# A change to a kernel

A Trainium2 kernel in raw Bass. Each change is traced through the code before it is run; then its result is given, and at the end why.

## The inputs

From the reference program:

~~~python
kernel_name = 'mk_flamingo_gated_d1_seqx_r4_56dd21'
~~~

The reference program's inputs, by name, type and shape:

~~~text
x: float32 [4, 512, 256]
ctx_768: float32 [4, 1601, 192]
g_xattn: float32 [1]
g_ffn: float32 [1]
L0_xattn_Wq: float32 [256, 256]
L0_xattn_bq: float32 [256]
L0_xattn_Wk: float32 [192, 256]
L0_xattn_bk: float32 [256]
L0_xattn_Wv: float32 [192, 256]
L0_xattn_bv: float32 [256]
L0_xattn_W1: float32 [256, 512]
L0_xattn_b1: float32 [512]
L0_xattn_W2: float32 [512, 256]
L0_xattn_b2: float32 [256]
L0_ffn_Wg_s: float32 [512, 256]
L0_ffn_Wu_s: float32 [512, 256]
L0_ffn_Wd_s: float32 [256, 512]
L0_ffn_Wg: float32 [8, 512, 256]
L0_ffn_Wu: float32 [8, 512, 256]
L0_ffn_Wd: float32 [8, 256, 512]
L0_ffn_Wr: float32 [8, 256]
L0_ffn_rb: float32 [8]
~~~

## The kernel

This version passes the check below. Parts that the changes do not touch are left out, as marked.

~~~python
from contextlib import ExitStack
import numpy as np
import concourse.bass as bass
from concourse import mybir
ALU = mybir.AluOpType
ACT = mybir.ActivationFunctionType
AX = mybir.AxisListType
F32 = mybir.dt.float32
F32R = mybir.dt.float32r
I32 = mybir.dt.int32
U32 = mybir.dt.uint32
P = 128
B, N, D = 4, 512, 256
M, C = 1601, 192
H, HD = 16, 16
F1 = 512
E = 8
DMA_RING = 4096
EPS = 1e-5
SCALE = HD ** -0.5
NT = N // P
TT = B * NT
MT = (M + P - 1) // P
MP = 1604
KCH = MP // 4
VJOBS = (MT + 1) // 2
SCH = 402
UNITS = B * H // 4
# ... lines 29 to 32 left out
NXB = 4
NYG = 4
EARLY = 10
GATHER_ORDER = list(range(EARLY, TT)) + list(range(EARLY))
LAST = slice(TT - NT, TT)
AT_LOGITS, AT_RANKS = 1, 2
STK = 3 * HD
# ... lines 40 to 46 stand in the diff
    if i < EARLY:
        return i
    return i - NBLK if i >= EARLY + NBLK else None
# ... lines 50 to 104 stand in the diff
            return whole.enter_context(nc.sbuf_tensor(name, shape, F32))
        x1 = kept("x1", [P, TT, D])
        stats, mv = kept("stats", [P, TT, 6]), kept("mv", [P, TT, 2])
# ... lines 108 to 113 left out
        cold = kept("cold", [P, 2 * MP])
        xn2 = parts[:, 0:TT * D].rearrange("p (t d) -> p t d", d=D)
        xn2T = parts[:, TT * D:2 * TT * D].rearrange("p (k n) -> p k n", k=2)
# ... lines 117 to 123 left out
def load_expert(sp, I, e, gu, down, done):
    for k in range(2):
        rows = slice(k * P, (k + 1) * P)
        sp.dma_start(gu[:, k, 0:F2], I["WgT"][e, rows, :]).then_inc(done, 16)
        sp.dma_start(gu[:, k, F2:2 * F2], I["WuT"][e, rows, :]).then_inc(done, 16)
    sp.dma_start(down, I["WdT"][e].rearrange("(k p) n -> p k n", p=P)).then_inc(done, 16)
def rstd_on_pool(nc, pool, tiles, mv, veps, rstd, power, ready, at, done, before):
    n = tiles.stop - tiles.start
    pool.wait_ge(ready, at)
    nc.gpsimd.tensor_scalar(veps[:, tiles], mv[:, tiles, 1], EPS, None, ALU.add).then_inc(done, 1)
    pool.wait_ge(done, before + 1)
    nc.gpsimd.tensor_tensor(rstd[:, tiles], veps[:, tiles], power[:, 0:n], ALU.pow).then_inc(done, 1)
# ... lines 136 to 170 stand in the diff
        kc = parts[:, 4 * N:4 * (N + MP)].rearrange("p (t c n) -> p t c n", t=2, c=2).bitcast(F32R)
        vp = sb("vp", [P, 2, MT, H, VW])
        kst = [sb(f"kst{i}", [P, 2, MP], F32R) for i in range(NKB)]
        qst = [sb(f"qst{i}", [P, 2, N], F32R) for i in range(NKB)]
        zeros = sb("zeros", [P, D])
        mpart = sb("mpart", [P, 4, NT, 4])
        mx = sb("mx", [P, 4, NT])
        mneg = sb("mneg", [16, P], F32R)
        probs = sb("probs", [P, NPB, 4, N])
        osb = sb("osb", [P, N])
        rden = sb("rden", [P, NT, 4])
        rspread = sb("rspread", [P, NT, 4, 32])
        on = sb("on", [P, 2, N])
        onc = sb("onc", [P, 2, N])
        h1 = sb("h1", [P, F1 // P, N])
        ytmp = sb("ytmp", [P, NT, D])
# ... lines 187 to 192 stand in the diff
        tanh_done = sem("tanh_done")
# ... lines 194 to 200 stand in the diff
        mx_ready = sem("mx_ready")
        st_full, exp_done, pv_done, pv_free = sem("st_full"), sem("exp_done"), sem("pv_done"), sem("pv_free")
        xn2_ready = sem("xn2_ready")
        ws_loaded = sem("ws_loaded")
# ... lines 205 to 211 stand in the diff
            def load_x(b):
                sp.dma_start(x1[:, b * NT:(b + 1) * NT, :],
# ... lines 214 to 237 stand in the diff
                    loaded = stack_loaded[u % NKB][p]
# ... lines 239 to 252 stand in the diff
                                 mneg[NT * h:NT * (h + 1), :].bitcast(F32)).then_inc(row_loaded[u % NKB], 16)
            sp.wait_ge(pool_ready, 5)
            sp.dma_start(xg_dram.rearrange("(j p) d -> p j d", p=P),
                         zeros[:, None, :].to_broadcast([P, NBLK, D])).then_inc(zeroed, 16)
            load_stacks(0)
            load_stacks(1)
            load_rows(0)
            load_ctx(1)
            for u in range(UNITS):
                b, hg = divmod(u, 4)
                if u + 2 < UNITS:
                    load_stacks(u + 2)
                if u > 0:
                    pack(u - 1)
                if u + 1 < UNITS:
                    load_rows(u + 1)
# ... lines 269 to 275 stand in the diff
            sp.wait_ge(ws_loaded, 80)
        @block.gpsimd
        def _(pool):
            nc.gpsimd.memset(power[:], -0.5)
            nc.gpsimd.memset(ident[:], 0.0).then_inc(pool_ready, 1)
            nc.gpsimd.memset(sel[:], 0.0).then_inc(pool_ready, 1)
            pool.wait_ge(pool_ready, 2)
            nc.gpsimd.affine_select(out=ident[:], in_=ident[:], compare_op=ALU.not_equal, fill=1.0, base=0,
                                    pattern=[[-1, P]], channel_multiplier=1).then_inc(pool_ready, 1)
            nc.gpsimd.affine_select(out=sel[:], in_=sel[:], compare_op=ALU.not_equal, fill=1.0, base=-HD,
                                    pattern=[[-32, 4]], channel_multiplier=1).then_inc(pool_ready, 1)
            nc.gpsimd.memset(zeros[:], 0.0)
            nc.gpsimd.memset(vp[:, :, :, :, HD:VW].rearrange("p c m h o -> p (c m h) o"), 1.0)
            for i in range(NKB):
                last = nc.gpsimd.memset(kst[i][:].bitcast(F32), 1.0)
            last.then_inc(pool_ready, 1)
# ... lines 292 to 296 left out
            for u in range(UNITS):
                if u % 4 == 1 and u // 4 + 2 < B:
                    make_rstd(u // 4 + 2)
# ... lines 300 to 317 stand in the diff
                             (b2[:], I["b2"].partition_broadcast(P)),
                             (gates[:, 0:1], I["g_xattn"].partition_broadcast(P)),
                             (gates[:, 1:2], I["g_ffn"].partition_broadcast(P)),
                             (wr[:], I["WrT"].rearrange("(k p) e -> p k e", p=P)),
                             (rb[:], I["rb"].partition_broadcast(P))):
                act.dma_start(dst, src).then_inc(w_loaded, 16)
            act.wait_ge(qk_loaded, 16 * QK_LOADS)
# ... lines 325 to 375 stand in the diff
                    pe.wait_ge(xn_ready, NT * (b + 1))
                    for t in range(NT):
# ... lines 378 to 384 stand in the diff
                elif kind == "K":
                    _, b, dt, q = job
                    pe.wait_ge(ctx_loaded, 64 * (b + 1))
                    for k, (w, c) in enumerate(((wk0, c0), (wk1, c1))):
                        last = nc.tensor.matmul(slot[:, 0:KCH], w[:, dt * P:(dt + 1) * P],
                                                c[:, q * KCH:(q + 1) * KCH], start=(k == 0), stop=(k == 1))
                elif kind == "V":
                    _, b, g = job
                    if (b, g) == (0, 0):
                        pe.wait_ge(w_loaded, 16 * W_LOADS)
                    for mt in range(2 * g, min(2 * g + 2, MT)):
                        w, i = key_rows(mt), mt % 2
# ... lines 397 to 410 stand in the diff
                elif kind == "SUM":
                    pe.wait_ge(pv_free, job[1] + 2)
                    for t in range(NT):
                        last = nc.tensor.matmul(slot[:, 4 * t:4 * t + 4], osb[:, t * P:(t + 1) * P],
                                                sel[:], start=True, stop=True)
                elif kind == "DIV":
# ... lines 417 to 421 left out
                elif kind == "XT2":
                    _, b, k = job
                    pe.wait_ge(xn2_ready, NT * (b + 1))
                    for t in range(NT):
                        last = nc.tensor.transpose(slot[:, t * P:(t + 1) * P],
# ... lines 427 to 433 stand in the diff
                            last = nc.tensor.matmul(slot[:, t * E:(t + 1) * E], xn2T[:, k, at:at + P],
                                                    wr[:, k, :], start=(k == 0), stop=(k == 1))
                elif kind == "W1":
                    _, b, f = job
                    for half in range(2):
                        pe.wait_ge(packed[half], 64 * 2 * (b + 1))
                    for k in range(2):
                        last = nc.tensor.matmul(slot, w1[:, k, f * P:(f + 1) * P], onc[:, k, :],
# ... lines 442 to 463 stand in the diff
                b, hg = divmod(u, 4)
# ... lines 465 to 496 stand in the diff
            parts = [0]
            def own(ins):
# ... lines 499 to 504 stand in the diff
                for i in range(b * NT, (b + 1) * NT):
                    last = nc.vector.bn_stats(stats[:, i, :], x1[:, i, :])
                own(last)
                for i in range(b * NT, (b + 1) * NT):
                    last = nc.vector.bn_aggr(mv[:, i, :], stats[:, i, :])
                last.then_inc(var_ready, 1)
            statistics(0)
# ... lines 512 to 517 stand in the diff
                                            ALU.subtract, ALU.mult).then_inc(xn_ready, 1)
            def second_norm():
# ... lines 520 to 527 left out
                for u in range(UNITS - NKB, UNITS):
                    for loaded in stack_loaded[u % NKB]:
                        dve.wait_ge(loaded, STACK_LOADS * (u // NKB + 1))
                dve.wait_ge(rstd_ready, 2 * B + 2)
# ... lines 532 to 629 stand in the diff
    with ExitStack() as ctx:
        def sb(name, shape, dt=F32):
            return ctx.enter_context(nc.sbuf_tensor(name, shape, dt))
        def sem(name):
            return ctx.enter_context(nc.semaphore(name))
# ... lines 635 to 665 left out
        w_e = [sem(f"w_e{e}") for e in range(E)]
        consts = sem("consts")
        ln = sem("ln")
        sq = sem("sq")
        xn2_ready, turned, xn2T_ready = sem("xn2_ready"), sem("turned"), sem("xn2T_ready")
        logits_full, logits_ready, exp_ready = sem("logits_full"), sem("logits_ready"), sem("exp_ready")
        owner_ready = sem("owner_ready")
        cnt_ready, rank_full, slots_ready = sem("cnt_ready"), sem("rank_full"), sem("slots_ready")
        step = sem("step")
        scattered = sem("scattered")
        gu_full, silu_done, h_ready = sem("gu_full"), sem("silu_done"), sem("h_ready")
        ht_full, ht_copied, y_full, y_out = sem("ht_full"), sem("ht_copied"), sem("y_full"), sem("y_out")
        t_full, xt_ready = sem("t_full"), sem("xt_ready")
        xb_loaded = [sem(f"xb_loaded{i}") for i in range(NXB)]
        y_stored = [sem(f"y_stored{i}") for i in range(NXB)]
        gathered = [sem(f"gathered{i}") for i in range(NYG)]
        combined, out_done = sem("combined"), sem("out_stored")
# ... lines 683 to 685 left out
        def _(sp):
            for e in range(E):
                load_expert(sp, I, e, wgu[:, e], wd[:, e], w_e[e])
            def load_block(r):
                if r >= NXB:
                    sp.wait_ge(t_full, r - NXB + 1)
                sp.dma_start(xb[:, r % NXB, :], xg_dram[r * P:(r + 1) * P, :]).then_inc(xb_loaded[r % NXB], 16)
            sp.wait_ge(scattered, 16 * 2 * TT)
            for r in range(NXB - 1):
                load_block(r)
            for r in range(NBLK):
                if r + NXB - 1 < NBLK:
                    load_block(r + NXB - 1)
                sp.wait_ge(y_out, EARLY + r + 1)
                sp.dma_start(yg_dram[r * P:(r + 1) * P, :], ysb[:, r % NXB, :]).then_inc(y_stored[r % NXB], 16)
            for n, t in enumerate(GATHER_ORDER[TT - EARLY:]):
                sp.wait_ge(combined, TT - EARLY + n + 1)
                sp.dma_start(O["out"][t // NT, (t % NT) * P:(t % NT + 1) * P, :], x1[:, t, :]).then_inc(out_done, 16)
            for n, t in enumerate(range(EARLY, TT)):
                sp.wait_ge(y_out, EARLY + NBLK + n + 1)
                sp.dma_start(O["out"][t // NT, (t % NT) * P:(t % NT + 1) * P, :], x1[:, t, :]).then_inc(out_done, 16)
            sp.wait_ge(out_done, 16 * TT)
        @block.gpsimd
        def _(pool):
# ... lines 710 to 732 left out
        def _(act):
# ... lines 734 to 738 left out
            def take_ht(i):
# ... lines 740 to 742 left out
                nc.scalar.activation(hT[:, i % 2].rearrange("p k n -> p (k n)"), ht_ps[:, i % 2, :],
                                     ACT.Copy).then_inc(ht_copied, 1)
            for i in range(JOBS + 1):
# ... lines 746 to 749 left out
                if i == AT_LOGITS:
                    act.wait_ge(logits_ready, 1)
                    nc.scalar.activation(prob[:], logit[:], ACT.Exp, scale=-1.0).then_inc(exp_ready, 1)
        @block.tensor
        def _(pe):
# ... lines 755 to 769 left out
            def ranks():
# ... lines 771 to 773 left out
                at, n = TT * E, TT * E
# ... lines 775 to 837 left out
        def _(dve):
# ... lines 839 to 883 left out
            def make_slots():
# ... lines 885 to 887 left out
                src, reach = 0, 1
                while reach < TT:
# ... lines 890 to 892 left out
                    src, reach = 1 - src, 2 * reach
# ... lines 894 to 922 left out
            def take_y(i):
# ... lines 924 to 930 left out
                if t is not None:
                    dst = acc[:, t, :]
                else:
                    dst = ysb[:, r % NXB, :]
# ... lines 935 to 950 left out
            for i in range(JOBS + 2):
# ... lines 952 to 961 left out
                if i >= late:
                    steps = TT - EARLY
# ... lines 964 to 967 left out
def score_at(q):
    return q * SCH if q < 3 else MP - SCH
# ... lines 970 to 1003 left out
~~~

## The check

Each version is built for the chip and then run in the instruction-level simulator with its race detector on. The run must end, and the outputs must be finite and agree with the reference within bounds. A version can fail by a data race, a semaphore race, a deadlock, NaN or inf, wrong values, a read of memory that it has not written, or a refusal by the build. The simulator fills memory that was never written with NaN and refuses most reads of bytes that still belong to an earlier tile. The race detector takes semaphore waits and drains, with what follows from them, as order. Queue order serves between TensorE's matmuls and transposes, except in the row-tile case below; on another engine it does not order a compute instruction's write after an earlier compute instruction's read, whatever the distance. It also counts as data races, when nothing orders them, two engines on one PSUM bank and 32-partition quadrant, reads included; two matmuls from different row tiles of one tiling mode into one bank and quadrant; and two Pool instructions in which different Q7 cores both read or both write the same 16 partitions, the cores being counted from each operand's start partition. A wait on an engine's compute instruction covers its earlier compute instructions. Most reads of SBUF or PSUM bytes last written under another tensor's name are refused, padding included.

## Change 1, to the kernel above

~~~diff
--- before.py
+++ after.py
@@ -40,7 +40,8 @@
 NKB = 3
 NPB = 2
 LEAD = 3
-NSLOT = 4
+NS = 3
+NW = 4
 NST = 3
 VW = HD + 1
 def tile_of(i):
@@ -50,55 +51,56 @@
 def key_rows(mt):
     return min(P, M - mt * P)
 def schedule():
-    def proj(b):
-        return ([("XT", b, dt) for dt in range(2)] + [("Q", b, dt) for dt in range(2)],
-                [("K", b, dt, q) for dt in range(2) for q in range(4)],
-                [("V", b, g) for g in range(VJOBS)])
     def scores(u):
-        return [("S", u, 2 * p + j, t, q) for p in range(2) for t in range(NT) for q in range(4) for j in range(2)]
-    qj, k, v = proj(0)
-    prologue = k + qj + v + scores(0) + [("MX", 0)]
-    jobs = [[] for _ in range(UNITS * MT)]
+        return [("S", u, p, t, q) for p in range(2) for t in range(NT) for q in range(4)]
+    def x_jobs(b):
+        return [("XT", b, dt) for dt in range(2)], [("Q", b, dt) for dt in range(2)]
+    def k_jobs(b):
+        return [("K", b, dt, q) for dt in range(2) for q in range(4)]
+    def v_jobs(b):
+        return [("V", b, g) for g in range(VJOBS)]
+    chunks = [[] for _ in range(UNITS * MT)]
+    early = scores(0)
     for u in range(1, UNITS):
-        chunks, start = scores(u), MT * (u - 1) - LEAD
-        for n, chunk in enumerate(chunks):
-            at = start + n * MT // len(chunks)
+        start = MT * (u - 1) - LEAD
+        for n, chunk in enumerate(scores(u)):
+            at = start + n * MT // len(scores(u))
             if at < 0:
-                prologue.append(chunk)
+                early.append(chunk)
             else:
-                jobs[at].append(chunk)
-        jobs[start + MT].append(("MX", u))
+                chunks[at].append(chunk)
+    others = [[] for _ in range(UNITS * MT)]
     for u in range(UNITS):
         b, hg = divmod(u, 4)
-        extra = {}
+        at = {mt: others[MT * u + mt] for mt in range(MT)}
         if u > 0:
-            extra[1], extra[2] = [("SUM", u - 1)], [("DIV", u - 1)]
+            at[2].append(("SUM", u - 1))
+            at[4].append(("DIV", u - 1))
+        if u + 1 < UNITS:
+            at[MT - LEAD].append(("MX", u + 1))
+        if hg == 0 and b > 0:
+            for f, mt in enumerate((7, 8, 9, 11)):
+                at[mt].append(("W1", b - 1, f))
+            at[12].append(("W2", b - 1, 0))
+        if hg == 1 and b > 0:
+            at[0].append(("W2", b - 1, 1))
+        if hg == 1 and b + 1 < B:
+            xt, q = x_jobs(b + 1)
+            for mt, job in zip((1, 3, 5, 6, 7, 8, 9, 11, 12), xt + q + k_jobs(b + 1)):
+                at[mt].append(job)
+        if hg == 2 and b + 1 < B:
+            for mt, job in zip((0, 1, 3, 5, 6, 7, 8, 9, 11, 12), k_jobs(b + 1)[5:] + v_jobs(b + 1)):
+                at[mt].append(job)
         if u == UNITS - 1:
             for n in range(B - 1):
-                extra[7 + 2 * n] = [("XT2", n, 0), ("XT2", n, 1)]
-                extra[8 + 2 * n] = [("LG", n)]
-        if hg == 0 and b > 0:
-            for f in range(F1 // P):
-                extra[5 + f] = [("W1", b - 1, f)]
-            extra[10], extra[11] = [("W2", b - 1, 0)], [("W2", b - 1, 1)]
-        if b + 1 < B:
-            qj, k, v = proj(b + 1)
-            if hg == 1:
-                extra[3], extra[5], extra[6] = qj[0:2], qj[2:3], qj[3:4]
-                for n in range(5):
-                    extra[8 + n] = k[n:n + 1]
-            if hg == 2:
-                extra[0] = k[5:6]
-                extra[1], extra[3] = extra[1] + k[6:7], k[7:8]
-                for n in range(VJOBS):
-                    extra[4 + n] = v[n:n + 1]
-        for mt, more in extra.items():
-            jobs[MT * u + mt] += more
-    steps = [(m // MT, m % MT, sorted(jobs[m], key=lambda job: job[0] != "S")) for m in range(UNITS * MT)]
+                for mt, job in zip((3 * n + 5, 3 * n + 6, 3 * n + 7), (("XT2", n, 0), ("XT2", n, 1), ("LG", n))):
+                    at[min(mt, MT - 1)].append(job)
+    xt, q = x_jobs(0)
+    first = k_jobs(0) + xt + q + v_jobs(0)
     b = B - 1
-    epilogue = ([("SUM", UNITS - 1), ("DIV", UNITS - 1)] + [("W1", b, f) for f in range(F1 // P)] +
-                [("W2", b, 0), ("W2", b, 1)])
-    return prologue, steps, epilogue
+    last = ([("SUM", UNITS - 1), ("DIV", UNITS - 1)] + [("W1", b, f) for f in range(F1 // P)] +
+            [("W2", b, 0), ("W2", b, 1)])
+    return first, early, [(m // MT, m % MT, chunks[m], others[m]) for m in range(UNITS * MT)], last
 def build(nc, I, O):
     with ExitStack() as whole:
         def kept(name, shape):
@@ -136,35 +138,45 @@
 def attention(nc, I, x1, stats, mv, veps, power, rstd, tg, ident, xg_dram,
               parts, cold, shared):
     xn2, xn2T, wgu_s, wd_s, wr, rb, logit = shared
-    prologue, steps, epilogue = schedule()
-    order = list(prologue)
-    for _, _, jobs in steps:
-        order += jobs
-    order += epilogue
-    slot_of = {job: n for n, job in enumerate(order)}
+    first, early, steps, last_jobs = schedule()
+    order = first + [("MX", 0)] + [job for _, _, _, jobs in steps for job in jobs] + last_jobs
+    place = {job: n for n, job in enumerate(order)}
+    inner = range(len(first) + 1, len(order) - len(last_jobs))
+    def bank(n):
+        return 0 if n in inner else n % NW
+    before_in_bank = {}
+    held = {}
+    for n in range(len(order)):
+        if bank(n) in held:
+            before_in_bank[n] = order[held[bank(n)]]
+        held[bank(n)] = n
+    by_act = [job for job in order if job[0] in ("XT", "V", "W1")]
+    by_dve = [job for job in order if job[0] not in ("XT", "V", "W1")]
     leading = [job for job in order if job[0] in ("Q", "K")]
-    def hi_count(job):
-        return leading.index(job) + 1
+    freed = {job: n + 1 for jobs in (by_act, by_dve) for n, job in enumerate(jobs)}
+    hi_count = {job: n + 1 for n, job in enumerate(leading)}
+    pairs = early + [pair for _, _, chunk, _ in steps for pair in chunk]
+    pair_at = {pair: n for n, pair in enumerate(pairs)}
     def count(job):
-        return slot_of[job] + 1
+        return place[job] + 1
     with ExitStack() as ctx:
         def sb(name, shape, dt=F32):
             return ctx.enter_context(nc.sbuf_tensor(name, shape, dt))
         def sem(name):
             return ctx.enter_context(nc.semaphore(name))
-        ring = ctx.enter_context(nc.psum_tensor("ring", [P, NSLOT, 512], F32))
-        st_ps = ctx.enter_context(nc.psum_tensor("st_ps", [P, NST, 512], F32))
+        s_ps = ctx.enter_context(nc.psum_tensor("s_ps", [P, NS, 512], F32))
+        work = ctx.enter_context(nc.psum_tensor("work", [P, NW, 512], F32))
         pv_ps = ctx.enter_context(nc.psum_tensor("pv_ps", [P, 512], F32))
         gates = sb("gates", [P, 2])
         sel = sb("sel", [P, 4])
         wq = sb("wq", [P, 2, D])
-        wk0, wk1 = sb("wk0", [P, D]), sb("wk1", [C - P, D])
-        wv0, wv1 = sb("wv0", [P, D]), sb("wv1", [C - P, D])
+        wk0, wk1 = sb("wk0", [P, D]), sb("wk1", [P, D])
+        wv0, wv1 = sb("wv0", [P, D]), sb("wv1", [P, D])
         bq, bk, b1 = sb("bq", [P, 2]), sb("bk", [P, 2]), sb("b1", [P, F1 // P])
-        bv, b2 = sb("bv", [P, D]), sb("b2", [P, D])
+        b2 = sb("b2", [P, D])
         w1 = sb("w1", [P, 2, F1])
         w2 = sb("w2", [P, F1 // P, D])
-        c0, c1 = cold[:, 0:MP], cold[0:C - P, MP:2 * MP]
+        c0, c1 = cold[:, 0:MP], cold[:, MP:2 * MP]
         xn = sb("xn", [P, NT, D])
         xnT = sb("xnT", [P, 2, N])
         qc = parts[:, 0:4 * N].rearrange("p (t c n) -> p t c n", t=2, c=2).bitcast(F32R)
@@ -187,6 +199,7 @@
         x_loaded, w_loaded = [sem(f"x_loaded{b}") for b in range(B)], sem("w_loaded")
         qk_loaded = sem("qk_loaded")
         ctx_loaded = sem("ctx_loaded")
+        padded = sem("padded")
         packed = [sem("packed0"), sem("packed1")]
         pool_ready = sem("pool_ready")
         var_ready, rstd_ready = sem("var_ready"), sem("rstd_ready")
@@ -194,7 +207,8 @@
         spread_ready = sem("spread_ready")
         hi_ready = sem("hi_ready")
         xn_ready = sem("xn_ready")
-        ring_full, ring_free = sem("ring_full"), sem("ring_free")
+        s_full, s_free = sem("s_full"), sem("s_free")
+        job_full, free_act, free_dve = sem("job_full"), sem("free_act"), sem("free_dve")
         dve_part = sem("dve_part")
         stack_loaded = [[sem(f"stack_loaded{i}_{p}") for p in range(2)] for i in range(NKB)]
         row_loaded = [sem(f"row_loaded{i}") for i in range(NKB)]
@@ -205,7 +219,7 @@
         x1_ready = sem("x1_ready")
         zeroed = sem("zeroed")
         QK_LOADS, W_LOADS = 5, 11
-        STACK_LOADS = 16 * 2 * 6
+        STACK_LOADS = 16 * 2 * 4
         block = ctx.enter_context(nc.Block())
         @block.sync
         def _(sp):
@@ -214,24 +228,24 @@
                              I["x"][b].rearrange("(t p) d -> p t d", p=P)).then_inc(x_loaded[b], 16)
             def load_ctx(b):
                 if b > 0:
-                    sp.wait_ge(ring_full, count(("V", b - 1, VJOBS - 1)))
+                    sp.wait_ge(job_full, count(("V", b - 1, VJOBS - 1)))
                 for dst, r0, r1 in ((c0, 0, P), (c1, P, C)):
-                    sp.dma_start(dst[:, 0:M], I["ctxT"][b, r0:r1, :]).then_inc(ctx_loaded, 16)
-                    sp.dma_start(dst[:, M:MP], I["ctxT"][b, r0:r1, 2 * M - MP:M]).then_inc(ctx_loaded, 16)
+                    sp.dma_start(dst[0:r1 - r0, 0:M], I["ctxT"][b, r0:r1, :]).then_inc(ctx_loaded, 16)
+                    sp.dma_start(dst[0:r1 - r0, M:MP], I["ctxT"][b, r0:r1, 2 * M - MP:M]).then_inc(ctx_loaded, 16)
             load_ctx(0)
             for b in range(B):
                 load_x(b)
             def pack(u):
-                sp.wait_ge(ring_free, count(("DIV", u)))
+                sp.wait_ge(free_dve, freed["DIV", u])
                 b, hg = divmod(u, 4)
                 if hg == 0 and b > 0:
-                    sp.wait_ge(ring_full, count(("W1", b - 1, F1 // P - 1)))
+                    sp.wait_ge(job_full, count(("W1", b - 1, F1 // P - 1)))
                 for h in range(4):
                     at = 64 * (hg % 2) + HD * h
                     sp.dma_start(onc[at:at + HD, hg // 2, :], on[32 * h:32 * h + HD, u % 2, :]).then_inc(packed[u % 2], 16)
             def load_stacks(u):
                 b, hg = divmod(u, 4)
-                sp.wait_ge(ring_free, max(count(("K", b, 1, 3)), count(("Q", b, 1))))
+                sp.wait_ge(free_dve, max(freed["K", b, 1, 3], freed["Q", b, 1]))
                 if u >= NKB:
                     sp.wait_ge(st_full, 4 * MT * (u - NKB + 1))
                 for p in range(2):
@@ -239,14 +253,17 @@
                     for j in range(2):
                         head = 4 * hg + 2 * p + j
                         dt, r = head // 8, HD * (head % 8)
-                        for g, (qpart, kpart) in enumerate(((0, 0), (0, 1), (1, 0))):
-                            at = 64 * j + HD * g
-                            sp.dma_start(kst[u % NKB][at:at + HD, p, :].bitcast(F32),
-                                         kc[r:r + HD, dt, kpart, :].bitcast(F32)).then_inc(loaded, 16)
-                            sp.dma_start(qst[u % NKB][at:at + HD, p, :].bitcast(F32),
-                                         qc[r:r + HD, dt, qpart, :].bitcast(F32)).then_inc(loaded, 16)
+                        both, third = slice(64 * j, 64 * j + 2 * HD), slice(64 * j + 2 * HD, 64 * j + STK)
+                        sp.dma_start(kst[u % NKB][both, p, :].bitcast(F32),
+                                     kc[r:r + HD, dt].bitcast(F32)).then_inc(loaded, 16)
+                        sp.dma_start(qst[u % NKB][both, p, :].bitcast(F32),
+                                     qc[r:r + HD, dt, 0:1, :].to_broadcast([HD, 2, N]).bitcast(F32)).then_inc(loaded, 16)
+                        sp.dma_start(kst[u % NKB][third, p, :].bitcast(F32),
+                                     kc[r:r + HD, dt, 0, :].bitcast(F32)).then_inc(loaded, 16)
+                        sp.dma_start(qst[u % NKB][third, p, :].bitcast(F32),
+                                     qc[r:r + HD, dt, 1, :].bitcast(F32)).then_inc(loaded, 16)
             def load_rows(u):
-                sp.wait_ge(ring_free, count(("MX", u)))
+                sp.wait_ge(free_dve, freed["MX", u])
                 for h in range(4):
                     at = 64 * (h % 2) + STK
                     sp.dma_start(qst[u % NKB][at:at + 1, h // 2, :].rearrange("o (t n) -> o t n", n=P).bitcast(F32),
@@ -269,7 +286,7 @@
                 if hg == 2 and b + 2 < B:
                     load_ctx(b + 2)
                 if u == UNITS - 2:
-                    sp.wait_ge(ring_full, count(("V", B - 1, VJOBS - 1)))
+                    sp.wait_ge(job_full, count(("V", B - 1, VJOBS - 1)))
                     load_expert(sp, I, E, wgu_s, wd_s, ws_loaded)
             pack(UNITS - 1)
             sp.wait_ge(zeroed, 16)
@@ -300,18 +317,19 @@
                 if u == UNITS - 1:
                     rstd_on_pool(nc, pool, slice(0, TT - NT), mv, veps, rstd, power, var_ready, B + 1,
                                  rstd_ready, 2 * B)
-                pool.wait_ge(ring_free, count(("SUM", u)))
+                pool.wait_ge(free_dve, freed["SUM", u])
                 nc.gpsimd.tensor_copy(rspread[:], rden[:, :, :, None].to_broadcast([P, NT, 4, 32])
                                       ).then_inc(spread_ready, 1)
         @block.scalar
         def _(act):
-            for dst, src in ((wk0[:], I["Wk"][0:P, :]), (wk1[:], I["Wk"][P:C, :]),
+            for dst, src in ((wk0[:], I["Wk"][0:P, :]), (wk1[0:C - P, :], I["Wk"][P:C, :]),
                              (bk[:], I["bk"]),
                              (wq[:], I["Wq"].rearrange("(k p) n -> p k n", p=P)),
                              (bq[:], I["bq"])):
                 act.dma_start(dst, src).then_inc(qk_loaded, 16)
-            for dst, src in ((wv0[:], I["Wv"][0:P, :]), (wv1[:], I["Wv"][P:C, :]),
-                             (bv[:], I["bv"].partition_broadcast(P)),
+            act.wait_ge(padded, 2)
+            for dst, src in ((wv0[:], I["Wv"][0:P, :]), (wv1[0:C - P, :], I["Wv"][P:C, :]),
+                             (wv1[C - P:C - P + 1, :], I["bv"].partition_broadcast(1)),
                              (w1[:], I["W1"].rearrange("(k p) n -> p k n", p=P)),
                              (w2[:], I["W2"].rearrange("(k p) n -> p k n", p=P)),
                              (b1[:], I["b1"]),
@@ -325,51 +343,78 @@
             def take_pv(u):
                 act.wait_ge(pv_done, MT * (u + 1))
                 if u > 0:
-                    act.wait_ge(ring_free, count(("DIV", u - 1)))
+                    act.wait_ge(free_dve, freed["DIV", u - 1])
                 nc.scalar.activation(osb[:], pv_ps[:], ACT.Copy).then_inc(pv_free, 1)
-            def take_hi(job):
-                if job[0] not in ("Q", "K"):
-                    return
-                b = job[1]
-                dt = job[2]
-                if job[0] == "Q" and dt == 0 and b > 0:
-                    u = 4 * b - 1
-                    for loaded in stack_loaded[u % NKB]:
-                        act.wait_ge(loaded, STACK_LOADS * (u // NKB + 1))
-                act.wait_ge(ring_full, count(job))
-                slot = ring[:, slot_of[job] % NSLOT]
-                if job[0] == "Q":
-                    last = nc.scalar.activation(qc[:, dt, 0, :], slot, ACT.Identity, bias=bq[:, dt:dt + 1])
-                else:
-                    q = job[3]
-                    last = nc.scalar.activation(kc[:, dt, 0, q * KCH:(q + 1) * KCH], slot[:, 0:KCH], ACT.Identity,
-                                                bias=bk[:, dt:dt + 1])
-                last.then_inc(hi_ready, 1)
-            for job in prologue:
-                take_hi(job)
+            def take(job):
+                kind, b = job[0], job[1]
+                slot = work[:, bank(place[job])]
+                if kind == "Q":
+                    dt = job[2]
+                    if dt == 0 and b > 0:
+                        u = 4 * b - 1
+                        for loaded in stack_loaded[u % NKB]:
+                            act.wait_ge(loaded, STACK_LOADS * (u // NKB + 1))
+                    act.wait_ge(job_full, count(job))
+                    nc.scalar.activation(qc[:, dt, 0, :], slot, ACT.Identity, bias=bq[:, dt:dt + 1]
+                                         ).then_inc(hi_ready, 1)
+                elif kind == "K":
+                    _, b, dt, q = job
+                    act.wait_ge(job_full, count(job))
+                    nc.scalar.activation(kc[:, dt, 0, q * KCH:(q + 1) * KCH], slot[:, 0:KCH], ACT.Identity,
+                                         bias=bk[:, dt:dt + 1]).then_inc(hi_ready, 1)
+                elif kind == "XT":
+                    if b > 0:
+                        act.wait_ge(job_full, count(("Q", b - 1, 1)))
+                    act.wait_ge(job_full, count(job))
+                    nc.scalar.activation(xnT[:, job[2], :], slot, ACT.Copy).then_inc(free_act, 1)
+                elif kind == "V":
+                    _, b, g = job
+                    mts = min(2, MT - 2 * g)
+                    w = key_rows(2 * g + mts - 1)
+                    if b >= 2 and g == 0:
+                        act.wait_ge(pv_done, 4 * MT * (b - 1))
+                    act.wait_ge(job_full, count(job))
+                    nc.scalar.activation(vp[0:w, b % 2, 2 * g:2 * g + mts, :, 0:HD],
+                                         slot[0:w, 0:mts * D].rearrange("p (m h d) -> p m h d", h=H, d=HD), ACT.Copy
+                                         ).then_inc(free_act, 1)
+                elif kind == "W1":
+                    f = job[2]
+                    if b > 0:
+                        act.wait_ge(job_full, count(("W2", b - 1, 1)))
+                    act.wait_ge(job_full, count(job))
+                    nc.scalar.activation(h1[:, f, :], slot, ACT.Relu, bias=b1[:, f:f + 1]).then_inc(free_act, 1)
+            for job in first:
+                take(job)
             act.wait_ge(w_loaded, 16 * W_LOADS)
             nc.scalar.activation(tg[:], gates[:], ACT.Tanh).then_inc(tanh_done, 1)
-            for u in range(UNITS):
-                for mt in range(MT):
-                    w, m = key_rows(mt), MT * u + mt
-                    for h in range(4):
-                        act.wait_ge(st_full, 4 * m + h + 1)
-                        if h == 0 and m >= NPB:
-                            act.wait_ge(pv_done, m - NPB + 1)
-                        nc.scalar.activation(probs[0:w, m % NPB, h, :], st_ps[0:w, (4 * m + h) % NST, :], ACT.Exp,
-                                             scale=SCALE).then_inc(exp_done, 1)
-                    if mt == 0 and u > 0:
-                        take_pv(u - 1)
-                    for job in steps[m][2]:
-                        take_hi(job)
+            for u, mt, _, jobs in steps:
+                w, m = key_rows(mt), MT * u + mt
+                for h in range(4):
+                    act.wait_ge(st_full, 4 * m + h + 1)
+                    if h == 0 and m >= NPB:
+                        act.wait_ge(pv_done, m - NPB + 1)
+                    nc.scalar.activation(probs[0:w, m % NPB, h, :], work[0:w, 1 + (4 * m + h) % NST, :], ACT.Exp,
+                                         scale=SCALE).then_inc(exp_done, 1)
+                    if h == 1:
+                        for job in jobs:
+                            take(job)
+                if mt == 0 and u > 0:
+                    take_pv(u - 1)
             take_pv(UNITS - 1)
+            for job in last_jobs:
+                take(job)
         @block.tensor
         def _(pe):
+            def free_bank(job):
+                if job in by_act:
+                    pe.wait_ge(free_act, freed[job])
+                else:
+                    pe.wait_ge(free_dve, freed[job])
             def do(job):
-                n = slot_of[job]
-                slot = ring[:, n % NSLOT]
-                if n >= NSLOT:
-                    pe.wait_ge(ring_free, n - NSLOT + 1)
+                n = place[job]
+                slot = work[:, bank(n)]
+                if n in before_in_bank:
+                    free_bank(before_in_bank[n])
                 kind = job[0]
                 if kind == "XT":
                     _, b, dt = job
@@ -378,7 +423,7 @@
                         last = nc.tensor.transpose(slot[:, t * P:(t + 1) * P], xn[:, t, dt * P:(dt + 1) * P], ident[:])
                 elif kind == "Q":
                     _, b, dt = job
-                    pe.wait_ge(ring_free, count(("XT", b, 1)))
+                    pe.wait_ge(free_act, freed["XT", b, 1])
                     for k in range(2):
                         last = nc.tensor.matmul(slot, wq[:, k, dt * P:(dt + 1) * P], xnT[:, k, :],
                                                 start=(k == 0), stop=(k == 1))
@@ -397,14 +442,6 @@
                         for k, (c, wv) in enumerate(((c0, wv0), (c1, wv1))):
                             last = nc.tensor.matmul(slot[0:w, i * D:(i + 1) * D], c[:, mt * P:mt * P + w], wv[:, :],
                                                     start=(k == 0), stop=(k == 1))
-                elif kind == "S":
-                    _, u, h, t, q = job
-                    if h % 2 == 0 and (t, q) == (0, 0):
-                        pe.wait_ge(stack_loaded[u % NKB][h // 2], STACK_LOADS * (u // NKB + 1))
-                    at = 64 * (h % 2)
-                    last = nc.tensor.matmul(slot[:, 0:SCH], qst[u % NKB][at:at + STK, h // 2, t * P:(t + 1) * P],
-                                            kst[u % NKB][at:at + STK, h // 2, score_at(q):score_at(q) + SCH],
-                                            start=True, stop=True)
                 elif kind == "MX":
                     pe.wait_ge(mx_ready, job[1] + 1)
                     last = nc.tensor.transpose(slot[0:16, 0:P], mx[:].rearrange("p h t -> p (h t)"), ident[:])
@@ -427,7 +464,7 @@
                                                    xn2[:, b * NT + t, k * P:(k + 1) * P], ident[:])
                 elif kind == "LG":
                     b = job[1]
-                    pe.wait_ge(ring_free, count(("XT2", b, 1)))
+                    pe.wait_ge(free_dve, freed["XT2", b, 1])
                     for t in range(NT):
                         at = (b * NT + t) * P
                         for k in range(2):
@@ -442,22 +479,33 @@
                                                 start=(k == 0), stop=(k == 1))
                 elif kind == "W2":
                     _, b, half = job
-                    pe.wait_ge(ring_free, count(("W1", b, F1 // P - 1)))
+                    pe.wait_ge(free_act, freed["W1", b, F1 // P - 1])
                     for i in range(2):
                         t = 2 * half + i
                         for k in range(F1 // P):
                             last = nc.tensor.matmul(slot[:, i * D:(i + 1) * D], h1[:, k, t * P:(t + 1) * P],
                                                     w2[:, k, :], start=(k == 0), stop=(k == F1 // P - 1))
-                last.then_inc(ring_full, 1)
+                last.then_inc(job_full, 1)
+            def score(pair):
+                _, u, p, t, q = pair
+                if (t, q) == (0, 0):
+                    pe.wait_ge(stack_loaded[u % NKB][p], STACK_LOADS * (u // NKB + 1))
+                for j in range(2):
+                    n = 2 * pair_at[pair] + j
+                    rows = slice(64 * j, 64 * j + STK)
+                    if n >= NS:
+                        pe.wait_ge(s_free, n - NS + 1)
+                    nc.tensor.matmul(s_ps[:, n % NS, 0:SCH], qst[u % NKB][rows, p, t * P:(t + 1) * P],
+                                     kst[u % NKB][rows, p, score_at(q):score_at(q) + SCH],
+                                     start=True, stop=True).then_inc(s_full, 1)
             def st(u, mt, h):
                 w, idx = key_rows(mt), 4 * (MT * u + mt) + h
                 if mt == 0 and h == 0:
                     pe.wait_ge(row_loaded[u % NKB], 64 * (u // NKB + 1))
                 if idx >= NST:
                     pe.wait_ge(exp_done, idx - NST + 1)
-                at = 64 * (h % 2)
-                rows = slice(at, at + STK + 1)
-                nc.tensor.matmul(st_ps[0:w, idx % NST, :], kst[u % NKB][rows, h // 2, mt * P:mt * P + w],
+                rows = slice(64 * (h % 2), 64 * (h % 2) + STK + 1)
+                nc.tensor.matmul(work[0:w, 1 + idx % NST, :], kst[u % NKB][rows, h // 2, mt * P:mt * P + w],
                                  qst[u % NKB][rows, h // 2, :], start=True, stop=True).then_inc(st_full, 1)
             def pv(m):
                 u, mt = divmod(m, MT)
@@ -465,32 +513,39 @@
                 w = key_rows(mt)
                 pe.wait_ge(exp_done, 4 * (m + 1))
                 if mt == 0:
-                    pe.wait_ge(ring_free, count(("V", b, VJOBS - 1)))
+                    pe.wait_ge(free_act, freed["V", b, VJOBS - 1])
                     pe.wait_ge(pv_free, u + 1)
                 for h in range(4):
                     last = nc.tensor.matmul(pv_ps[32 * h:32 * h + VW, :], vp[0:w, b % 2, mt, 4 * hg + h, :],
                                             probs[0:w, m % NPB, h, :], start=(mt == 0), stop=(mt == MT - 1))
                 last.then_inc(pv_done, 1)
             pe.wait_ge(pool_ready, 4)
+            pe.wait_ge(padded, 3)
             pe.wait_ge(qk_loaded, 16 * QK_LOADS)
-            for job in prologue:
+            for job in first:
                 do(job)
-            for u, mt, jobs in steps:
-                chunks = [job for job in jobs if job[0] == "S"]
-                others = [job for job in jobs if job[0] != "S"]
-                for p in range(2):
-                    for job in chunks[2 * p:2 * p + 2]:
-                        do(job)
-                    for j in range(2):
-                        st(u, mt, 2 * p + j)
-                for job in chunks[4:]:
+            for pair in early[:2 * 16]:
+                score(pair)
+            do(("MX", 0))
+            for pair in early[2 * 16:]:
+                score(pair)
+            pe.wait_ge(free_dve, freed["MX", 0])
+            pe.wait_ge(free_act, freed["V", 0, VJOBS - 1])
+            for u, mt, chunk, jobs in steps:
+                for pair in chunk[0:1]:
+                    score(pair)
+                for h in range(2):
+                    st(u, mt, h)
+                for job in jobs:
                     do(job)
+                for pair in chunk[1:]:
+                    score(pair)
+                for h in range(2, 4):
+                    st(u, mt, h)
                 if MT * u + mt > 0:
                     pv(MT * u + mt - 1)
-                for job in others:
-                    do(job)
             pv(MT * UNITS - 1)
-            for job in epilogue:
+            for job in last_jobs:
                 do(job)
         @block.vector
         def _(dve):
@@ -499,6 +554,9 @@
                 parts[0] += 1
                 ins.then_inc(dve_part, 1)
                 dve.wait_ge(dve_part, parts[0])
+            nc.vector.memset(wk1[64:P, :], 0.0).then_inc(padded, 1)
+            nc.vector.memset(wv1[64:P, :], 0.0).then_inc(padded, 1)
+            nc.vector.memset(c1[64:P, :], 1.0).then_inc(padded, 1)
             nc.vector.memset(pv_ps[:], 0.0).then_inc(pv_free, 1)
             def statistics(b):
                 dve.wait_ge(x_loaded[b], 16)
@@ -512,6 +570,8 @@
             dve.wait_ge(qk_loaded, 16 * QK_LOADS)
             def normalise(b):
                 dve.wait_ge(rstd_ready, 2 * b + 2)
+                if b > 0:
+                    dve.wait_ge(job_full, count(("XT", b - 1, 1)))
                 for t in range(NT):
                     i = b * NT + t
                     nc.vector.tensor_scalar(xn[:, t, :], x1[:, i, :], mv[:, i, 0:1], rstd[:, i:i + 1],
@@ -532,98 +592,95 @@
                 for t in tiles:
                     nc.vector.tensor_scalar(xn2[:, t, :], x1[:, t, :], mv[:, t, 0:1], rstd[:, t:t + 1],
                                             ALU.subtract, ALU.mult).then_inc(xn2_ready, 1)
+            def top_of(pair):
+                _, u, p, t, q = pair
+                if (p, t, q) == (0, 0, 0) and u >= 1:
+                    dve.wait_ge(mx_ready, u)
+                for j in range(2):
+                    n = 2 * pair_at[pair] + j
+                    dve.wait_ge(s_full, n + 1)
+                    nc.vector.tensor_reduce(mpart[:, 2 * p + j, t, q:q + 1], s_ps[:, n % NS, 0:SCH], AX.X, ALU.max
+                                            ).then_inc(s_free, 1)
+                if (p, t, q) == (1, NT - 1, 3):
+                    dve.wait_ge(s_free, n + 1)
+                    if u >= 1:
+                        dve.wait_ge(job_full, count(("MX", u - 1)))
+                    nc.vector.tensor_reduce(mx[:], mpart[:], AX.X, ALU.max).then_inc(mx_ready, 1)
             def do(job):
-                n = slot_of[job]
-                slot = ring[:, n % NSLOT]
+                slot = work[:, bank(place[job])]
                 kind = job[0]
-                if kind == "XT" and job[2] == 0:
-                    normalise(job[1])
-                    if job[1] + 1 < B:
-                        statistics(job[1] + 1)
-                dve.wait_ge(ring_full, n + 1)
-                if kind == "XT":
-                    nc.vector.tensor_copy(xnT[:, job[2], :], slot).then_inc(ring_free, 1)
-                elif kind == "LG":
+                if kind in ("XT", "V", "W1"):
+                    return
+                dve.wait_ge(job_full, count(job))
+                if kind == "LG":
                     at = job[1] * NT
                     nc.vector.tensor_tensor(logit[:, at:at + NT], slot[:, 0:NT * E].rearrange("p (t e) -> p t e", e=E),
                                             rb[:, None, :].to_broadcast([P, NT, E]), ALU.add
-                                            ).then_inc(ring_free, 1)
+                                            ).then_inc(free_dve, 1)
                 elif kind == "XT2":
                     _, b, k = job
-                    nc.vector.tensor_copy(xn2T[:, k, b * N:(b + 1) * N], slot).then_inc(ring_free, 1)
+                    nc.vector.tensor_copy(xn2T[:, k, b * N:(b + 1) * N], slot).then_inc(free_dve, 1)
                 elif kind == "Q":
                     _, b, dt = job
-                    dve.wait_ge(hi_ready, hi_count(job))
+                    dve.wait_ge(hi_ready, hi_count[job])
                     nc.vector.scalar_tensor_tensor(out=qc[:, dt, 1, :], in0=slot, scalar=bq[:, dt:dt + 1],
                                                    in1=qc[:, dt, 0, :].bitcast(F32), op0=ALU.add, op1=ALU.subtract
-                                                   ).then_inc(ring_free, 1)
+                                                   ).then_inc(free_dve, 1)
                 elif kind == "K":
                     _, b, dt, q = job
                     cols = slice(q * KCH, (q + 1) * KCH)
-                    dve.wait_ge(hi_ready, hi_count(job))
+                    dve.wait_ge(hi_ready, hi_count[job])
                     nc.vector.scalar_tensor_tensor(out=kc[:, dt, 1, cols], in0=slot[:, 0:KCH], scalar=bk[:, dt:dt + 1],
                                                    in1=kc[:, dt, 0, cols].bitcast(F32), op0=ALU.add, op1=ALU.subtract
-                                                   ).then_inc(ring_free, 1)
-                elif kind == "V":
-                    _, b, g = job
-                    mts = min(2, MT - 2 * g)
-                    w = key_rows(2 * g + mts - 1)
-                    if (b, g) == (0, 0):
-                        dve.wait_ge(w_loaded, 16 * W_LOADS)
-                    if b >= 2 and g == 0:
-                        dve.wait_ge(pv_done, 4 * MT * (b - 1))
-                    for i in range(mts):
-                        last = nc.vector.tensor_tensor(
-                            vp[0:w, b % 2, 2 * g + i, :, 0:HD],
-                            slot[0:w, i * D:(i + 1) * D].rearrange("p (h d) -> p h d", d=HD),
-                            bv[0:w].rearrange("p (h d) -> p h d", d=HD), ALU.add)
-                    last.then_inc(ring_free, 1)
-                elif kind == "S":
-                    _, u, h, t, q = job
-                    if (h, t, q) == (0, 0, 0) and u >= 1:
-                        dve.wait_ge(mx_ready, u)
-                    last = nc.vector.tensor_reduce(mpart[:, h, t, q:q + 1], slot[:, 0:SCH], AX.X, ALU.max)
-                    last.then_inc(ring_free, 1)
-                    if (h, t, q) == (3, NT - 1, 3):
-                        dve.wait_ge(ring_free, n + 1)
-                        nc.vector.tensor_reduce(mx[:], mpart[:], AX.X, ALU.max).then_inc(mx_ready, 1)
+                                                   ).then_inc(free_dve, 1)
                 elif kind == "MX":
                     u = job[1]
                     if u >= 1:
                         dve.wait_ge(row_loaded[(u - 1) % NKB], 64 * ((u - 1) // NKB + 1))
-                    nc.vector.tensor_scalar(mneg[:], slot[0:16, 0:P], -1.0, None, ALU.mult).then_inc(ring_free, 1)
+                    nc.vector.tensor_scalar(mneg[:], slot[0:16, 0:P], -1.0, None, ALU.mult).then_inc(free_dve, 1)
                 elif kind == "SUM":
-                    nc.vector.reciprocal(rden[:].rearrange("p t h -> p (t h)"), slot[:, 0:16]).then_inc(ring_free, 1)
+                    nc.vector.reciprocal(rden[:].rearrange("p t h -> p (t h)"), slot[:, 0:16]).then_inc(free_dve, 1)
                 elif kind == "DIV":
                     u = job[1]
                     if u >= 2:
                         dve.wait_ge(packed[u % 2], 64 * (u // 2))
-                    nc.vector.tensor_tensor(on[:, u % 2, :], osb[:], slot, ALU.mult).then_inc(ring_free, 1)
-                elif kind == "W1":
-                    f = job[2]
-                    nc.vector.tensor_scalar(h1[:, f, :], slot, b1[:, f:f + 1], 0.0, ALU.add, ALU.max
-                                            ).then_inc(ring_free, 1)
+                    nc.vector.tensor_tensor(on[:, u % 2, :], osb[:], slot, ALU.mult).then_inc(free_dve, 1)
                 elif kind == "W2":
                     _, b, half = job
                     for i in range(2):
                         last = nc.vector.tensor_tensor(ytmp[:, 2 * half + i, :], slot[:, i * D:(i + 1) * D], b2[:],
                                                        ALU.add)
-                    last.then_inc(ring_free, 1)
-                    dve.wait_ge(ring_free, n + 1)
+                    last.then_inc(free_dve, 1)
+                    dve.wait_ge(free_dve, freed[job])
                     dve.wait_ge(tanh_done, 1)
                     for t in range(2 * half, 2 * half + 2):
                         i = b * NT + t
                         nc.vector.scalar_tensor_tensor(out=x1[:, i, :], in0=ytmp[:, t, :], scalar=tg[:, 0:1],
                                                        in1=x1[:, i, :], op0=ALU.mult, op1=ALU.add
                                                        ).then_inc(x1_ready, 1)
-            for job in prologue:
+            for job in first:
+                if job == ("XT", 0, 0):
+                    normalise(0)
+                    statistics(1)
                 do(job)
-            for u, mt, jobs in steps:
+            for pair in early[:2 * 16]:
+                top_of(pair)
+            do(("MX", 0))
+            for pair in early[2 * 16:]:
+                top_of(pair)
+            for u, mt, chunk, jobs in steps:
+                b, hg = divmod(u, 4)
+                for pair in chunk:
+                    top_of(pair)
                 for job in jobs:
                     do(job)
+                if hg == 1 and mt == 0 and b + 1 < B:
+                    normalise(b + 1)
+                    if b + 2 < B:
+                        statistics(b + 2)
                 if u == UNITS - 1 and mt == 2:
                     second_norm()
-            for job in epilogue:
+            for job in last_jobs:
                 do(job)
 def experts(nc, I, O, x1, stats, mv, veps, power, rstd, tg, ident, xg_dram, yg_dram, shared):
     xn2, xn2T, wgu_s, wd_s, wr, rb, logit = shared
~~~

### Trace

1. Hunks in order.
- Constants: NSLOT goes; NS=3, NW=4.
- schedule(): scores become pairs; returns first, early, steps, last.
- order, place, bank(n), before_in_bank, by_act, by_dve, freed, pair_at.
- PSUM: s_ps (3 banks), work (4), pv_ps (1). wk1, wv1, c1 grow to 128 partitions; bv tile removed.
- Semaphores: padded, s_full, s_free, job_full, free_act, free_dve. STACK_LOADS=128.
- SP: waits renamed; stack loads merged, 4 DMAs per head.
- Pool: SUM wait on free_dve.
- ACT: bv goes into wv1 row 64; take() evacuates XT, V, W1; Exp reads work banks 1-3.
- PE: free_bank, score(), st into work, new loop order.
- DVE: three padding memsets, normalise wait, top_of(), new loop order.

2. PSUM and counts. 3+4+1 = 8 banks, which fits. Stack loads per p: 2 heads × 4 DMAs × 16 = 128, equal to STACK_LOADS. The second ACT list holds wv0, wv1, bv, w1, w2, b1, b2, two gates, wr, rb = 11 = W_LOADS.

3. Padding. C-P = 64. The memsets write partitions 64..127 of wk1, wv1, c1; the DMAs into wk1, wv1 and c1 write partitions 0..63. The bv DMA into wv1[64] follows `act.wait_ge(padded, 2)`, so it lands after the wv1 memset. PE reads all three after `pe.wait_ge(padded, 3)`. K gains 0×1, V gains bv×1. c1 is written under "cold", its own name. load_expert at u=14 follows job_full for ("V",3,6), which follows the memset through PE.

4. Merged stack layout. Source `kc[r:r+HD, dt]` is [16,2,MP], destination 32 partitions. In element order row 2d+c gets k[d], part c. The q source broadcast gives row 2d+c = q_hi[d]. The products are hi·hi and hi·lo, and `third` gives q_lo·k_hi: the same three terms. Dim 0 carries the partitions on both sides, later dims stay within a row. Whether the builder accepts shapes [32,MP] against [16,2,MP] is not in the printed lines.

5. Banks at the prologue. first has 8+2+2+7 = 19 jobs, places 0..18, bank n%4. MX0 is place 18+1 = 19, bank 3; inner starts at 20, all bank 0. Banks 1-3 then pass to st. `pe.wait_ge(free_dve, freed["MX", 0])` covers MX0, Q and K reads; `free_act` at V(0,6) covers the V and XT reads. Epilogue jobs follow pv(207), which waits exp_done 832, so all Exp reads of banks 1-3 are done. Both hand-overs close.

6. Row tiles in s_ps. j=0 uses rows 0..47 into bank n%3, j=1 rows 64..111 into (n+1)%3: different banks. Reuse waits `s_free, n - NS + 1`. st reuse waits `exp_done, idx - NST + 1`. Both sit behind a reader of the earlier matmul.

7. Deadlock across PE, ACT, DVE? Per step PE runs chunk[0], st0, st1, jobs, chunk[1:], st2, st3. DVE runs all top_of, then jobs. PE's job at step m needs the previous job freed. With one job per step that job is in an earlier step, whose chunks PE has issued. With two jobs in one step, where the first is one that DVE frees, the second waits for DVE's do of the first, which sits behind all top_of of that step, and these need PE's chunk[1:]. So a step with two jobs, the first freed by DVE, and two or more pairs would cycle.

8. Which steps hold two jobs? hg=0: slots 2,4,10,7,8,9,11,12. hg=1: 2,4,10,0(W2),1,3,5,6,7,8,9,11,12. hg=2: 2,4,10,0,1,3,5,6,7,8,9,11,12. All distinct. u=15: SUM 2, DIV 4, no MX, then 5,6,7; 8,9,10; 11,12, min(13,12)=12. Step 12 holds XT2(2,1) and LG(2). scores(15) start at 13·14-3 = 179 and end at 179+12 = 191, below 195, so unit 15 has no chunks. The cycle does not form. zip coverage: hg=1 takes 9 jobs (xt, q, K[0:5]); hg=2 takes K[5:] and 7 V = 10.

9. MX timing. scores(u+1) end at 13u-3+31·13//32 = 13u+9; MX(u+1) is at mt=10. DVE's mx reduce follows step 9's pairs plus job_full of MX(u), long issued. For u=0, early holds 32 pairs of unit 0 and 8 of unit 1 (n·13//32<3 gives n≤7); SP issues load_stacks(0), (1) before load_rows(0). No cycle.

10. Stack and SP chain. scores(u) begin at step 10 of unit u-2; load_stacks(u) is issued at SP iteration u-2 and waits st_full for unit u-3 and K(b,1,3). For u=4: K(1,1,3) is k_jobs[7], at hg=2 mt=3 of u=2, before step 10 of u=2. SP's preceding load_rows(2) waits MX(2) at u=1 mt=10. ACT's Q(1,0) at u=1 mt=5 waits the stacks of unit 3, issued at SP iteration 1 after st_full 52. Iteration 0's load_rows(1) waits MX(1), u=0 mt=10. All reachable. take_pv(u-1) at mt=0 needs pv(m-1), issued after st3 of that step; pv(m) waits pv_free at step m+1. SUM at mt=2 waits pv_free u+1. No cycle.

11. kc overwrite. K(b+1) writes follow Q(b+1,0) on ACT, which waited stacks of unit 4b+3 for both p; units 4b+1 and 4b+2 use other semaphores. ACT ran Exp for unit 4b+1, and PE scored unit 4b+2 from step 10 of unit 4b, both p? p=1 begins at n=16, step 13·(4b+1)-3+6 = unit 4b+1 mt=3, before Q at mt=5, and job_full carries it. Closed.

12. Buffers whose writer or reader moved.
- xn: normalise waits job_full XT(b-1,1).
- xnT, h1: ACT waits job_full of Q and W2.
- vp: pv_done 52(b-1) kept. V g=6 has mts=1, w=65; rows beyond are not read.
- mpart, mx: waits on mx_ready, s_free, job_full MX(u-1).
- rden: DVE's SUM(u) write against Pool's read for u-1; job_full SUM(u) follows DIV(u-1) on PE, whose wait on spread_ready is in lines left out.
- rspread: Pool's write follows free_dve SUM(u), after DIV(u-1) on PE.
- osb: take_pv waits DIV(u-1) freed.

13. Removed DVE wait. `dve.wait_ge(w_loaded…)` went with V. DVE reads b2 and rb after job_full, which follows PE's w_loaded wait at V(0,0). b1 on ACT follows its own wait.

14. Bank 0 with two readers. Q, K: ACT reads, DVE waits hi_ready, PE waits free_dve. take() runs at h==1, after st1; PE's job needs no st2.

15. DVE same-engine order on ytmp: W2(b) write against the x1 update of W2(b-1) reading ytmp. The free_dve increments of later DVE jobs, waited on by PE before W2(b), cover the earlier reads through job_full. statistics(b+2) writes stats and mv of other tiles; make_rstd(b+2) at u%4==1 gets var_ready at mt=0; normalise(b+1) needs rstd from four units earlier, and for b=0 from lines left out. Pool then waits SUM(u), so DIV(u-1) at mt=4 needs Pool past make_rstd? Its spread(u-1) precedes iteration u. Closed.

16. Semaphore single-producer check: free_act only ACT, free_dve only DVE, s_free DVE, padded DVE, each in list order. second_norm sits at u=15 mt=2; x1 of b=2 was finished at u=13 mt=0 on the same engine, its waits left out.

17. Weighing. No cycle or unordered access was found in the printed lines. The riskiest new accesses are st taking over work banks 1-3, closed by the two waits before the step loop, and the merged stack DMA, whose values hold by step 4 and whose acceptance is unseen. The forecast is a pass.

Verdict before the run: it passes the check (chance of passing: 66 in 100).

### Result

The version passed the check. It also gave the right result on a Trainium2 chip.

## Why change 1 passed

A near version failed with a data race:

~~~text
RaceCondition: Serialization hazard (Pool instruction with Q7 core 0 writing SBUF partitions 64-79 then Pool instruction with Q7 core 4 writing SBUF partitions 64-79): the earlier instruction is Pool instruction #5 and engine Pool is only synchronized with Pool instructions through #4 when the current instruction issues; two Q7 cores both reading, or both writing, the same 16 SBUF partitions at the same time can corrupt data and hang the Pool engine (seen on trn2 hardware). Make the Pool engine wait for the earlier instruction's completion before it issues the current one.
Earlier instruction:
[cut]
~~~

From that version to this one:

~~~diff
--- before.py
+++ after.py
@@ -269,5 +269,5 @@
                     sp.dma_start(qst[u % NKB][at:at + 1, h // 2, :].rearrange("o (t n) -> o t n", n=P).bitcast(F32),
                                  mneg[NT * h:NT * (h + 1), :].bitcast(F32)).then_inc(row_loaded[u % NKB], 16)
-            sp.wait_ge(pool_ready, 6)
+            sp.wait_ge(pool_ready, 5)
             sp.dma_start(xg_dram.rearrange("(j p) d -> p j d", p=P),
                          zeros[:, None, :].to_broadcast([P, NBLK, D])).then_inc(zeroed, 16)
@@ -294,9 +294,8 @@
         @block.gpsimd
         def _(pool):
-            nc.gpsimd.memset(c1[64:P, :], 1.0).then_inc(pool_ready, 1)
             nc.gpsimd.memset(power[:], -0.5)
             nc.gpsimd.memset(ident[:], 0.0).then_inc(pool_ready, 1)
             nc.gpsimd.memset(sel[:], 0.0).then_inc(pool_ready, 1)
-            pool.wait_ge(pool_ready, 3)
+            pool.wait_ge(pool_ready, 2)
             nc.gpsimd.affine_select(out=ident[:], in_=ident[:], compare_op=ALU.not_equal, fill=1.0, base=0,
                                     pattern=[[-1, P]], channel_multiplier=1).then_inc(pool_ready, 1)
@@ -521,6 +520,6 @@
                                             probs[0:w, m % NPB, h, :], start=(mt == 0), stop=(mt == MT - 1))
                 last.then_inc(pv_done, 1)
-            pe.wait_ge(pool_ready, 5)
-            pe.wait_ge(padded, 2)
+            pe.wait_ge(pool_ready, 4)
+            pe.wait_ge(padded, 3)
             pe.wait_ge(qk_loaded, 16 * QK_LOADS)
             for job in first:
@@ -558,4 +557,5 @@
             nc.vector.memset(wk1[64:P, :], 0.0).then_inc(padded, 1)
             nc.vector.memset(wv1[64:P, :], 0.0).then_inc(padded, 1)
+            nc.vector.memset(c1[64:P, :], 1.0).then_inc(padded, 1)
             nc.vector.memset(pv_ps[:], 0.0).then_inc(pv_free, 1)
             def statistics(b):
~~~

The easiest place to break was the new padding of partitions 64..127. With C-P = 64, the fills of `wk1[64:P]`, `wv1[64:P]` and `c1[64:P]` must land before the K and V matmuls. All three run on VectorE and increment `padded`; `pe.wait_ge(padded, 3)` orders them before PE's first job.

The near version issued `nc.gpsimd.memset(c1[64:P, :], 1.0)` on Pool, directly ahead of `nc.gpsimd.memset(power[:], -0.5)` with no wait. The deciding rule comes from the check and the message: cores are counted from each operand's start partition, and two different Q7 cores may not write the same 16 partitions unordered, even in different tensors. The c1 fill starts at 64, so core 0 writes 64-79; a fill starting at 0 gives 64-79 to core 4. The message is cut, but the c1 fill is the only printed Pool write that starts at 64, and moving it to VectorE cleared the race, so it is the earlier party; the later party is likely `power`.

The Trainium skill, "GPSIMD Engine Reference", says consecutive Pool instructions are no barrier between cores. On trn2 this has been seen to corrupt data and hang the engine, as the message says; the near version was not run on a chip.

In the passing kernel the unwaited Pool fills of `ident`, `sel`, `zeros`, `vp` and `kst` all start at partition 0, so each core keeps the same partitions.

The trace in hindsight. The forecast was right. Step 3 decided it, closing the VectorE padding with `pe.wait_ge(padded, 3)`, though it never asked which engine may fill from partition 64. Steps 5, 7 and 8 closed the bank hand-over and the slot cycle.

Step 15 says normalise(b+1) needs rstd "for b=0 from lines left out": both normalise(0) and normalise(1) depend on them, since the printed loop makes only make_rstd(2) and make_rstd(3); its "four units earlier" holds for those two, at u=1 and 5 against u=5 and 9. 

Steps 12, 15 and 16 rested on left-out lines. The result settles step 4's doubt: the builder accepted the merged stack DMAs.

To carry over. When a change adds a fill that starts at a partition other than 0, check its engine: on Pool, compare its start partition with its unwaited Pool neighbours, since the check counts Q7 cores from each operand's start and reports two cores writing the same 16 partitions as a race.
